# A change to a kernel

A Trainium2 kernel in raw Bass. Each change is traced through the code before it is run; then its result is given, and at the end why.

## The inputs

From the reference program:

~~~python
kernel_name = 'mk_hybrid_d1_jaxref_r8_f259c6'
~~~

The reference program's inputs, by name, type and shape:

~~~text
L0_attn_a_x: float32 [16, 256, 128]
L0_attn_a_head_dim_mask: int32 [128]
L0_attn_a_w_q: float32 [128, 128]
L0_attn_a_w_k: float32 [128, 128]
L0_attn_a_w_v: float32 [128, 128]
L0_attn_a_w_o: float32 [128, 128]
L0_attn_b_attn_W: float32 [128, 384]
L0_attn_b_attn_b: float32 [384]
L0_attn_b_out_W: float32 [128, 128]
L0_attn_b_out_b: float32 [128]
L0_ffn_router_w: float32 [128, 8]
L0_ffn_w1: float32 [8, 128, 512]
L0_ffn_b1: float32 [8, 512]
L0_ffn_w2: float32 [8, 512, 128]
L0_ffn_b2: float32 [8, 128]
L0_ffn_sw1: float32 [128, 512]
L0_ffn_sb1: float32 [512]
L0_ffn_sw2: float32 [512, 128]
L0_ffn_sb2: float32 [128]
~~~

## The kernel

This version passes the check below. Parts that the changes do not touch are left out, as marked.

~~~python
import math
from contextlib import ExitStack
import concourse.bass as bass
from concourse import mybir
ALU = mybir.AluOpType
ACT = mybir.ActivationFunctionType
AX = mybir.AxisListType
F32 = mybir.dt.float32
BF16 = mybir.dt.bfloat16
F32R = mybir.dt.float32r
I32 = mybir.dt.int32
U32 = mybir.dt.uint32
P = 128
SEQS, SEQ, D = 16, 256, 128
T = SEQS * SEQ
NT = T // P
PAIRS = SEQS // 2
E, F = 8, 512
# ... lines 19 to 21 left out
CHUNKS = CAP // P // CH
NCH = E * CHUNKS
PIECES = T // (CH * P)
FRONT = (10, 10)
ITEMS = PIECES + NCH
# ... lines 27 to 40 left out
HEADS, HD = 16, 8
# ... lines 42 to 45 left out
LEAD, SECOND, PLACED = 5, 8, 5
LIMITS, GATES = 7, 14
START = 4
# ... lines 49 to 60 left out
def valid(pair):
    return 0 <= pair < PAIRS
# ... lines 63 to 67 left out
def build(nc, x_in, hd_mask, w_q, w_k, w_v, w_o, attn_W, attn_b, out_W, out_b, router_w,
          w1, b1, w2, b2, sw1, sb1, sw2, sb2, out):
    with ExitStack() as ctx:
        def sb(name, shape, dt=F32):
            return ctx.enter_context(nc.sbuf_tensor(name, shape, dt))
        def sem(name):
            return ctx.enter_context(nc.semaphore(name))
# ... lines 75 to 78 left out
        bank = [ctx.enter_context(nc.psum_tensor(f"bank{k}", [P, 512], F32)) for k in range(8)]
        ident = sb("ident", [P, P])
        before = sb("before", [P, P], BF16)
# ... lines 82 to 95 left out
        bias_rows = sb("bias_rows", [38, P]); bias_T = sb("bias_T", [P, 38])
# ... lines 97 to 146 left out
        S = Signals()
        S.const_pool = sem("const_pool")
        S.const_dve = sem("const_dve")
        S.x_head = sem("x_head")
        S.x_second = sem("x_second")
        S.x_tail = sem("x_tail")
        S.w_in = sem("w_in")
        S.wqkv_in = sem("wqkv_in")
        S.w_moe_in = sem("w_moe_in")
        S.bias_in = sem("bias_in")
        S.bias_tr = sem("bias_tr")
        S.bias_set = sem("bias_set")
        S.w_tr = sem("w_tr")
        S.w_trs = sem("w_trs")
        S.wfold_mm = sem("wfold_mm")
        S.wfold = sem("wfold")
        S.zero_set = sem("zero_set")
        S.slots_zeroed = sem("slots_zeroed")
        S.rows_zeroed = sem("rows_zeroed")
        S.bdk_zeroed = sem("bdk_zeroed")
        S.key_mask = sem("key_mask")
        S.key_mask_in = sem("key_mask_in")
        S.query_mask = sem("query_mask")
        S.query_mask_out = sem("query_mask_out")
        S.ln_stats = sem("ln_stats")
        S.ln_mv = sem("ln_mv")
        S.ln_ve = sem("ln_ve")
        S.ln_rstd = sem("ln_rstd")
        S.xn_ready = sem("xn_ready")
        S.xn_tr = sem("xn_tr")
        S.xnT_ready = sem("xnT_ready")
        S.gv_done = sem("gv_done")
        S.gT_ready = sem("gT_ready")
        S.v_ready = sem("v_ready")
        S.scores_done = sem("scores_done")
        S.max_ready = sem("max_ready")
        S.probs_ready = sem("probs_ready")
        S.probs_tr = sem("probs_tr")
        S.pT_ready = sem("pT_ready")
        S.y_done = sem("y_done")
        S.rsum_ready = sem("rsum_ready")
        S.attn_added = sem("attn_added")
        S.ln2_stats = sem("ln2_stats")
        S.ln2_mv = sem("ln2_mv")
        S.ln2_ve = sem("ln2_ve")
        S.ln2_rstd = sem("ln2_rstd")
        S.ln_nb = sem("ln_nb")
        S.ln2_nb = sem("ln2_nb")
        S.ln_nm = sem("ln_nm")
        S.ln2_nm = sem("ln2_nm")
        S.xn2_ready = sem("xn2_ready")
        S.xn2_tr = sem("xn2_tr")
        S.xn2T_ready = sem("xn2T_ready")
        S.logits_done = sem("logits_done")
        S.lead = sem("lead")
        S.exped = sem("exped")
        S.second = sem("second")
        S.counts_done = sem("counts_done")
        S.placed = sem("placed")
        S.limits = sem("limits")
        S.gated = sem("gated")
        S.slots1 = sem("slots1")
        S.slots2_even = sem("slots2_even")
        S.slots2_odd = sem("slots2_odd")
        S.xg_used = sem("xg_used")
        S.row_set = sem("row_set")
        S.xT_hi = sem("xT_hi")
        S.xT_ready = sem("xT_ready")
        S.w1_hi = sem("w1_hi")
        S.sw1_split = sem("sw1_split")
        S.w1_split = sem("w1_split")
        S.bias_added = sem("bias_added")
        S.h_done = sem("h_done")
        S.h_ready = sem("h_ready")
        S.yo_done = sem("yo_done")
        S.yo_ready = sem("yo_ready")
        S.w1_in0 = sem("w1_in0")
        S.w1_in1 = sem("w1_in1")
        S.y_in0 = sem("y_in0")
        S.y_in1 = sem("y_in1")
        S.comb = sem("comb")
        S.y_used = sem("y_used")
        S.tail_scaled = sem("tail_scaled")
        S.diag_set = sem("diag_set")
        S.tail_mm = sem("tail_mm")
        S.tail_half_dve = sem("tail_half_dve")
        S.tail_dve = sem("tail_dve")
        S.stored = sem("stored")
        S.wb_in = sem("wb_in")
        S.init_b = sem("init_b")
        S.tb_done = sem("tb_done")
        S.tb_ready = sem("tb_ready")
        S.qk_done = sem("qk_done")
        S.qk32_ready = sem("qk32_ready")
        S.vb_done = sem("vb_done")
        S.vb_ready = sem("vb_ready")
        S.hilo_hi = sem("hilo_hi")
        S.hilo_done = sem("hilo_done")
        S.qks_stored0 = sem("qks_stored0")
        S.qks_stored1 = sem("qks_stored1")
        S.bdk_in0 = sem("bdk_in0")
        S.bdk_in1 = sem("bdk_in1")
        S.qc_in0 = sem("qc_in0")
        S.qc_in1 = sem("qc_in1")
        S.a_done = sem("a_done")
        S.amax_done = sem("amax_done")
        S.negT_done = sem("negT_done")
        S.neg_set = sem("neg_set")
        S.c_done = sem("c_done")
        S.exp_done = sem("exp_done")
        S.aff_done = sem("aff_done")
        S.pv_done = sem("pv_done")
        S.ot_ready = sem("ot_ready")
        S.otr_done = sem("otr_done")
        S.osum_ready = sem("osum_ready")
        S.on_ready = sem("on_ready")
        S.onT_done = sem("onT_done")
        S.onT_ready = sem("onT_ready")
        S.pr_done = sem("pr_done")
        S.xb_added = sem("xb_added")
        S.ob_added = sem("ob_added")
        S.v_set = sem("v_set")
# ... lines 269 to 292 left out
        def _(sp):
# ... lines 294 to 314 left out
            def weights(ge):
                h, e = ge % 2, ge % E
                sm = (S.w1_in0, S.w1_in1)[h]
                if ge >= 2:
                    l, last = (ge - 2) // E, CHUNKS * ((ge - 2) % E) + CHUNKS - 1
                    sp.wait_ge(S.yo_done, item_of_chunk(l, last) + 1)
# ... lines 321 to 416 left out
        def _(pool):
# ... lines 418 to 498 left out
            def dispatch(l, k):
                q, c, j = k // 8, k % 8 // 4, k % 4
                n, t = PAIRS * l + q, 4 * q + j
                if k % 4 == 0:
                    if c == 0:
                        pool.wait_ge(S.placed, PLACED * (n + 1))
# ... lines 505 to 527 left out
            def attn_a():
# ... lines 529 to 546 left out
                for i in range(2, PAIRS):
                    n = 2 * i
                    if i > 2:
                        pool.wait_ge(S.probs_tr, n + 1)
                        row()
                        pool.wait_ge(S.gv_done, min(n + 3, SEQS))
# ... lines 553 to 557 left out
                    pool.wait_ge(S.gv_done, min(n + 4, SEQS))
# ... lines 559 to 580 left out
            def causal(t, par, g):
                U = 2 * GRP * t + GRP * par + g
                first = pt[:, g % 2, 0:2, :].rearrange("p u (j q) -> p (u j) q", j=2)[:, :, 0:P]
                second = pt[:, g % 2, 2, :].rearrange("p (j q) -> p j q", j=4)
# ... lines 585 to 632 left out
        def _(pe):
# ... lines 634 to 645 left out
            pe.matmul(bank[2][:, P:2 * P], wT[:, 2, :], wo_m[:, :], start=True, stop=True).then_inc(S.wfold_mm, 1)
            RT_, GV_, KK_, SC_, PT_, Y_, R_ = bank[0], bank[1], bank[2], bank[3:5], bank[5], bank[6], bank[7]
# ... lines 648 to 673 left out
            def a_probs_transpose(n):
                par = n % 2
                pe.wait_ge(S.probs_ready, n + 1)
                need(pe, S.pT_ready, n)
                for kt in range(2):
                    for q in range(2):
                        m = pe.transpose(PT_[:, kt * SEQ + q * P:kt * SEQ + (q + 1) * P], probs[:, par, q, kt * P:(kt + 1) * P], ident[:, :])
                m.then_inc(S.probs_tr, 1)
            def a_values(n):
                par = n % 2
                pe.wait_ge(S.pT_ready, n + 1)
# ... lines 685 to 691 left out
            def r_transpose(n):
                t = 4 * (n % PAIRS)
                pe.wait_ge(S.xn2_ready, n + 1)
                if n == 0:
                    pe.wait_ge(S.bias_set, 1)
                need(pe, S.lead, LEAD * (n - 1) + 2)
                for j in range(4):
                    m = pe.transpose(R_[:, j * P:(j + 1) * P], xr[:, t + j, 0:D], ident[:, :])
                m.then_inc(S.xn2_tr, 1)
            def r_logits(n):
                t = 4 * (n % PAIRS)
                pe.wait_ge(S.xn2T_ready, n + 1)
                for j in range(4):
                    m = pe.matmul(R_[:, j * E:(j + 1) * E], xnT_all[:, (t + j) * P:(t + j + 1) * P], router[:, :], start=True, stop=True)
                m.then_inc(S.logits_done, 1)
            def counts(n, bk):
                q = n % PAIRS
                pe.wait_ge(S.second, SECOND * (n + 1))
                need(pe, S.placed, PLACED * (n - 1) + 1)
                kk, old, new = counted(bk), acc[:, (n + 1) % 2, :], acc[:, n % 2, :]
                mk = MK[:, 4 * q:4 * q + 4, :].unsqueeze(2).broadcast_to([P, 4, 2, 2 * E])
                pe.matmul(kk.rearrange("p t k e -> p t (k e)"), ones_bf[:, :], base_row[:, :].unsqueeze(1).broadcast_to([P, 4, 32]),
                          start=True, stop=False)
                pe.matmul(kk, before[:, :], mk, start=False, stop=False)
                if q > 0:
                    pe.matmul(kk.rearrange("p t k e -> p (t k) e"), ones_bf[:, :], old.unsqueeze(1).broadcast_to([P, 8, 2 * E]),
                              start=False, stop=False)
                pe.matmul(kk[:, :, 1, 0:E], ones_bf[:, :], new[:, E:2 * E].unsqueeze(1).broadcast_to([P, 4, E]), start=False, stop=False)
                for s in range(1, 4):
                    m = pe.matmul(kk[:, s:4], ones_bf[:, :], mk[:, 0:4 - s], start=False, stop=(s == 3))
                if q == PAIRS - 1:
                    m = pe.matmul(bk[:, 384:400], ones_bf[:, :], new, start=True, stop=True)
                m.then_inc(S.counts_done, 1)
            def attn_a_pair(i):
                n = 2 * i
                if valid(i):
# ... lines 728 to 733 stand in the diff
                    a_values(n)
                if 0 <= n + 3 < SEQS:
                    a_transpose(n + 3)
                if valid(i - 2):
                    counts(i - 2, KK_)
                if valid(i):
                    a_probs_transpose(n + 1)
                if 0 <= n + 2 < SEQS:
# ... lines 742 to 747 stand in the diff
                    r_logits(i - 1)
                if valid(i):
# ... lines 750 to 760 stand in the diff
                if piece_of(l, w) is not None:
                    wt = sw1_hl
                    pe.wait_ge(S.sw1_split, 2)
                else:
                    ge, c = E * l + (w - FRONT[l]) // CHUNKS, w - FRONT[l]
# ... lines 766 to 771 left out
                if w < 2 and l == 0:
                    if w == 0:
                        pe.wait_ge(S.gT_ready, SEQS)
                        pe.wait_ge(S.v_ready, SEQS)
                    else:
                        pe.wait_ge(S.placed, PLACED * (PAIRS - 3) + 1)
                        pe.wait_ge(S.probs_ready, SEQS - 1)
                if w < 2 and l == 1:
                    pe.wait_ge((S.amax_done, S.exp_done)[w], 3 * GRP * SEQS)
# ... lines 781 to 786 left out
            def second_mm(l, w):
                n = ITEMS * l + w
                if piece_of(l, w) is not None:
                    wt = sw2_s
                    pe.wait_ge(S.w_moe_in, 16 * 4)
                else:
                    wt = w2_s[(E * l + (w - FRONT[l]) // CHUNKS) % 2]
                pe.wait_ge(S.h_ready, n + 1)
                need(pe, S.yo_ready, n - 1)
                if w == 0:
                    pe.wait_ge((S.probs_ready, S.ot_ready)[l], SEQS)
                elif w == 1:
                    pe.wait_ge((S.attn_added, S.xb_added)[l], SEQS)
                elif w == 4:
                    pe.wait_ge(S.lead, LEAD * (PAIRS * (l + 1) - 1) + 2)
                for j in range(CH):
                    for f in range(FT):
                        m = pe.matmul(yb(w, l)[:, j * P:(j + 1) * P], hT[:, w % 2, f, j * P:(j + 1) * P], wt[:, f, :],
# ... lines 805 to 824 stand in the diff
                if k == 0:
                    if g == 0:
                        pe.wait_ge((S.qc_in0, S.qc_in1)[par], 64 * t + 64)
                        pe.wait_ge((S.bdk_in0, S.bdk_in1)[par], 16 * 12 * (t + 1))
# ... lines 829 to 841 left out
            def neg_transpose(t, par, g):
# ... lines 843 to 845 left out
                pe.transpose(MB[:, 0:P], negp[:, g % 2, :], ident[:, :]).then_inc(S.negT_done, 1)
# ... lines 847 to 922 left out
            def attn_b_pair(i):
                for h in range(2):
                    for g in range(GRP):
# ... lines 926 to 928 left out
                        if valid(g1[0]):
                            if g == 3 and h == 0 and valid(i - 3):
                                pe.wait_ge(S.placed, PLACED * (PAIRS + i - 3) + 1)
# ... lines 932 to 950 left out
                        if g == 2:
# ... lines 952 to 955 left out
                            if valid(i - 2) and h == 0:
                                r_transpose(PAIRS + i - 2)
                            if valid(i - 2) and h == 1:
                                r_logits(PAIRS + i - 2)
                            if valid(i - 3) and h == 0:
                                pe.wait_ge(S.neg_set, min(2 * GRP * i + g, GRP * SEQS))
                                counts(PAIRS + i - 3, MB)
                        if i == -1 and h == 0 and g == 2:
                            first_mm(0, ITEMS - 1)
                            pe.wait_ge(S.vb_ready, 1)
                            second_mm(0, ITEMS - 2)
                            pe.wait_ge(S.qk32_ready, 1)
                            second_mm(0, ITEMS - 1)
                            pe.wait_ge(S.yo_ready, ITEMS)
                        t, par, gg = shifted_group(i, h, g, -GRP)
                        if g == 3 and valid(t):
                            if valid(i - 2):
                                if h == 0:
                                    pe.wait_ge(S.xn2T_ready, PAIRS + i - 1)
                                else:
                                    pe.wait_ge(S.lead, LEAD * (PAIRS + i - 2) + 2)
                            o_back(t, par)
            def attn_b_end():
# ... lines 979 to 990 left out
                r_transpose(n - 1)
                counts(n - 2, MB)
# ... lines 993 to 996 left out
                r_logits(n - 1)
# ... lines 998 to 1000 left out
                first_mm(1, 0)
                first_mm(1, 1)
                second_mm(1, 0)
                counts(n - 1, MB)
                pe.wait_ge(S.on_ready, SEQS)
                r_transpose(n)
                first_mm(1, 2)
                r_logits(n)
                second_mm(1, 1)
# ... lines 1010 to 1016 stand in the diff
            for i in range(-1, PAIRS):
                attn_b_pair(i)
            attn_b_end()
            moe(1, START, ITEMS)
            second_mm(1, ITEMS - 1)
            pe.wait_ge(S.diag_set, 16)
            pe.wait_ge(S.limits, LIMITS * LAYERS)
            pe.wait_ge(S.xT_ready, ITEMS * LAYERS)
            pe.wait_ge(S.h_ready, ITEMS * LAYERS - 1)
# ... lines 1026 to 1034 left out
        def _(act):
# ... lines 1036 to 1039 left out
            act.dma_start(router[:, :], router_w).then_inc(S.bias_in, 16)
            act.dma_start(bias_rows[0:E * FT, :], b1.rearrange("e (f p) -> (e f) p", p=P)).then_inc(S.bias_in, 16)
            act.dma_start(bias_rows[E * FT:E * FT + FT, :], sb1.rearrange("(f p) -> f p", p=P)).then_inc(S.bias_in, 16)
            qkv_b = attn_b.rearrange("(h c d) -> c h d", c=3, d=8)
            act.dma_start(bias_rows[36:37, :], qkv_b[0:1].rearrange("c h d -> c h d")).then_inc(S.bias_in, 16)
            act.dma_start(bias_rows[37:38, :], qkv_b[1:2].rearrange("c h d -> c h d")).then_inc(S.bias_in, 16)
            act.wait_ge(S.wfold_mm, 1)
            act.activation(m_qk[:, :], bank[2][:, 0:P], ACT.Copy, scale=float(D) ** -0.5)
            act.activation(m_vo[:, :], bank[2][:, P:2 * P], ACT.Copy).then_inc(S.wfold, 1)
            RT_, GV_, SC_, PT_, R_ = bank[0], bank[1], bank[3:5], bank[5], bank[7]
            def xnT_copy(n):
# ... lines 1051 to 1053 left out
                act.activation(xnT[:, n % 2, :], RT_[:, 0:SEQ], ACT.Copy).then_inc(S.xnT_ready, 1)
            def v_copy(n):
                need(act, S.y_done, n - 1)
                act.activation(v_s[:, n % 2, :, :].rearrange("p a d -> p (a d)"), GV_[:, SEQ:2 * SEQ], ACT.Copy).then_inc(S.v_ready, 1)
# ... lines 1058 to 1065 left out
            def g_copy(n):
                act.wait_ge(S.gv_done, n + 1)
                need(act, S.scores_done, n)
                act.activation(gT[:, :], GV_[:, 0:SEQ], ACT.Copy).then_inc(S.gT_ready, 1)
            def p_copy(n):
                act.wait_ge(S.probs_tr, n + 1)
                need(act, S.y_done, n)
                act.activation(pT[:, :, :].rearrange("p a k -> p (a k)"), PT_[:, :], ACT.Copy).then_inc(S.pT_ready, 1)
            def r_copy(n):
                act.wait_ge(S.xn2_tr, n + 1)
                t = 4 * (n % PAIRS)
                act.activation(xnT_all[:, t * P:(t + 4) * P], R_[:, :], ACT.Copy).then_inc(S.xn2T_ready, 1)
            def gate_exps(n):
                q = n % PAIRS
                act.wait_ge(S.lead, LEAD * n + 2)
                act.activation(G[:, 4 * q:4 * q + 4, :], S_[:, :, :], ACT.Exp).then_inc(S.exped, 1)
            def attn_a_pair(i):
                n = 2 * i
                if valid(i):
                    p_copy(n)
                if 0 <= n + 2 < SEQS:
                    g_copy(n + 2)
                if 0 <= n + 1 < SEQS:
                    exps(n + 1)
                if 0 <= n + 2 < SEQS:
                    v_copy(n + 2)
                if 0 <= n + 3 < SEQS:
                    xnT_copy(n + 3)
                if valid(i):
# ... lines 1095 to 1100 stand in the diff
                    exps(n + 2)
                if valid(i - 1):
                    gate_exps(i - 1)
                if 0 <= n + 3 < SEQS:
# ... lines 1105 to 1116 stand in the diff
                b0 = E * FT if p is not None else FT * ((w - FRONT[l]) // CHUNKS)
                act.wait_ge(S.h_done, n + 1)
                need(act, S.yo_done, n - 1)
                for f in range(FT):
# ... lines 1121 to 1126 stand in the diff
                act.wait_ge(S.slots2_odd, 256 * (l + 1))
                if l == 0:
                    act.wait_ge(S.slots_zeroed, 16)
                    act.wait_ge(S.rows_zeroed, 16)
                by_block = x_slots[0:CH * P, :].rearrange("(i r) d -> r i d", r=BLK)
                g = NCH * l
# ... lines 1133 to 1147 stand in the diff
                            diagonal(k)
                    if l == 1 and w in TAIL_SCALE:
                        for q in TAIL_SCALE[w]:
                            scale_tail(q)
            def diagonal(k):
                t = 4 * BY_PE + k // 2
                act.wait_ge(S.gated, GATES * LAYERS)
                act.activation(diag(k), ident[:, :], ACT.Copy, scale=gate[:, k % 2, t:t + 1]).then_inc(S.diag_set, 1)
            def scale_tail(q):
                act.wait_ge(y_back[q], 32)
                act.wait_ge(S.gated, GATES * LAYERS)
                for t in range(4 * q, 4 * q + 4):
                    a = act.activation(y_all[:, 1, t, :], y_all[:, 1, t, :], ACT.Copy, scale=gate[:, 1, t:t + 1])
                a.then_inc(S.tail_scaled, 1)
            AB, CB, OB, MB, XB, ZB = bank[0:2], bank[2:4], bank[4], bank[5], bank[6], bank[7]
            def o_copy(t, par):
# ... lines 1164 to 1166 left out
                act.activation(oT[:, 0:2, :].rearrange("p g t -> p (g t)"), OB[:, :], ACT.Copy).then_inc(S.ot_ready, 1)
            def on_copy(t, par):
# ... lines 1169 to 1171 left out
                act.activation(onT[:, :], XB[:, 0:SEQ], ACT.Copy).then_inc(S.onT_ready, 1)
            def first_rows():
                rows = qk_rows[0].rearrange("(g r) a b t -> r g a b t", g=GRP)
                act.wait_ge(S.qks_stored0, 16)
                for k in range(BY_SP, 12):
                    part, j = divmod(k, 4)
                    act.dma_start(bdk[32 * part + HD * j:32 * part + HD * j + HD, 0, :, j, :].bitcast(F32),
                                  rows[HD * j:HD * j + HD, :, part % 2, 1, :]).then_inc(S.bdk_in0, 16)
                for part in range(3):
                    act.dma_start(qc[32 * part:32 * part + 32, 0, :, :].bitcast(F32), rows[:, :, part // 2, 0, :]).then_inc(S.qc_in0, 16)
            def bt_copy(t, par):
# ... lines 1183 to 1185 left out
                act.activation(xnT[:, par, :], ZB[:, 0:SEQ], ACT.Copy).then_inc(S.tb_ready, 1)
            def qk_bias(t, par):
# ... lines 1188 to 1190 left out
                act.activation(qk32[:, 0, :], XB[:, 0:SEQ], ACT.Identity, bias=bq_s[:, 0:1], scale=HD ** -0.5)
                act.activation(qk32[:, 1, :], XB[:, SEQ:2 * SEQ], ACT.Identity, bias=bias_T[:, 37:38]).then_inc(S.qk32_ready, 1)
            def neg_copy(t, par, g):
                U = 2 * GRP * t + GRP * par + g
                act.wait_ge(S.negT_done, U + 1)
                act.activation(qc[96:P, par, g, 0:P], MB[96:P, 0:P], ACT.Copy)
                act.activation(qc[96:P, par, g, P:SEQ], MB[64:96, 0:P], ACT.Copy).then_inc(S.neg_set, 1)
# ... lines 1198 to 1211 left out
            def norms_b(q):
                act.wait_ge(S.ln_nb, q)
                act.wait_ge(S.tb_done, 2 * q)
                for j in range(4):
                    a = act.activation(xn[:, j, :], x[:, 4 * q + j, :], ACT.Identity, bias=nb[:, j:j + 1],
                                       scale=rstd[:, 4 * q + j:4 * q + j + 1])
                a.then_inc(S.xn_ready, 1)
            def norms_r(q):
# ... lines 1220 to 1224 left out
                for j in range(4):
                    a = act.activation(xr[:, 4 * q + j, 0:D], x[:, 4 * q + j, :], ACT.Identity, bias=nb2[:, j:j + 1],
                                       scale=rstd2[:, j:j + 1])
                a.then_inc(S.xn2_ready, 1)
            def attn_b_pair(i):
                for h in range(2):
                    for g in range(GRP):
# ... lines 1232 to 1241 left out
                        if i == -1 and h == 0 and g == 2:
                            silus(0, ITEMS - 1)
                            first_rows()
                        if g == 3 and h == 0 and valid(i - 2):
                            r_copy(PAIRS + i - 2)
# ... lines 1247 to 1254 left out
                        if g == 3 and h == 1 and valid(i - 2):
                            gate_exps(PAIRS + i - 2)
# ... lines 1257 to 1261 left out
            def attn_b_end():
# ... lines 1263 to 1267 left out
                r_copy(n - 1)
                o_copy(t, 1)
                gate_exps(n - 1)
                on_copy(t, 1)
                silus(1, 0)
                silus(1, 1)
                r_copy(n)
# ... lines 1275 to 1281 stand in the diff
            attn_b_end()
            moe(1, START, ITEMS)
        @block.vector
        def _(dve):
            dve.memset(mask_f[:, :], 0.0).then_inc(S.const_dve, 1)
            dve.memset(xg_all[:, :], 0.0).then_inc(S.zero_set, 1)
            SC_, Y_, R_ = bank[3:5], bank[6], bank[7]
# ... lines 1289 to 1316 left out
            def norm_r(n, j):
                t = 4 * (n % PAIRS) + j
                if j == 0:
                    if n == PAIRS:
                        dve.wait_ge(S.slots1, 512)
                        dve.wait_ge(S.slots2_even, 256)
                        dve.wait_ge(S.slots2_odd, 256)
                    dve.wait_ge(S.ln2_rstd, n + 1)
                a = dve.tensor_scalar(xr[:, t, 0:D], x[:, t, :], mv2[:, j, 0:1], rstd2[:, j:j + 1], ALU.subtract, ALU.mult)
                if j == 3:
                    a.then_inc(S.xn2_ready, 1)
# ... lines 1328 to 1330 left out
            logits = R_[:, 0:4 * E].rearrange("p (t e) -> p t e", t=4)
            def lead(n, k):
                q, done = n % PAIRS, LEAD * n + k
                if k == 0:
                    dve.wait_ge(S.logits_done, n + 1)
                    dve.tensor_reduce(r1[:, :], logits, AX.X, ALU.max).then_inc(S.lead, 1)
                    return
                dve.wait_ge(S.lead, done)
                if k == 1:
                    need(dve, S.exped, n)
                    dve.tensor_tensor(S_[:, :, :], logits, over_e(r1[:, :]), ALU.subtract).then_inc(S.lead, 1)
                elif k == 2:
                    dve.scalar_tensor_tensor(out=t1[:, :, :], in0=S_[:, :, :], scalar=0.0, in1=rev_b, op0=ALU.is_ge, op1=ALU.mult
                                             ).then_inc(S.lead, 1)
                elif k == 3:
                    dve.tensor_reduce(r2[:, :], t1[:, :, :], AX.X, ALU.max).then_inc(S.lead, 1)
                else:
                    dve.tensor_tensor(MK[:, 4 * q:4 * q + 4, E:2 * E], t1[:, :, :], over_e(r2[:, :]), ALU.is_equal).then_inc(S.lead, 1)
            def second(n, k):
                q, done = n % PAIRS, SECOND * n + k
                mk = MK[:, 4 * q:4 * q + 4, :]
                if k == 0:
                    dve.wait_ge(S.exped, n + 1)
                    dve.wait_ge(S.lead, LEAD * (n + 1))
                    dve.scalar_tensor_tensor(out=t2[:, :, :], in0=mk[:, :, E:2 * E], scalar=0.5, in1=G[:, 4 * q:4 * q + 4, :],
                                             op0=ALU.is_lt, op1=ALU.mult).then_inc(S.second, 1)
                    return
                dve.wait_ge(S.second, done)
                if k == 1:
                    dve.tensor_reduce(r3[:, :], t2[:, :, :], AX.X, ALU.max).then_inc(S.second, 1)
                elif k == 2:
                    dve.tensor_tensor(t3[:, :, :], t2[:, :, :], over_e(r3[:, :]), ALU.is_equal).then_inc(S.second, 1)
                elif k == 3:
                    dve.tensor_tensor(t3[:, :, :], t3[:, :, :], rev_b, ALU.mult).then_inc(S.second, 1)
                elif k == 4:
                    dve.tensor_reduce(r4[:, :], t3[:, :, :], AX.X, ALU.max).then_inc(S.second, 1)
                elif k == 5:
                    dve.tensor_tensor(mk[:, :, 0:E], t3[:, :, :], over_e(r4[:, :]), ALU.is_equal).then_inc(S.second, 1)
                elif k == 6:
                    dve.tensor_reduce(cnt[:, :], mk.rearrange("p t e -> p e t"), AX.X, ALU.add).then_inc(S.second, 1)
                else:
                    need(dve, S.counts_done, n)
                    new, old = acc[:, n % 2, :], acc[:, (n + 1) % 2, :]
                    if q == 0:
                        dve.tensor_copy(new, cnt[:, :]).then_inc(S.second, 1)
                    else:
                        dve.tensor_tensor(new, old, cnt[:, :], ALU.add).then_inc(S.second, 1)
            def placed(n, k, bk):
                q, done = n % PAIRS, PLACED * n + k
                rr = RR[:, 4 * q:4 * q + 4, :]
                if k == 0:
                    dve.wait_ge(S.counts_done, n + 1)
                    mk = MK[:, 4 * q:4 * q + 4, :].unsqueeze(2).broadcast_to([P, 4, 2, 2 * E])
                    dve.tensor_tensor(sel[:, :, :, :], mk, counted(bk), ALU.mult).then_inc(S.placed, 1)
                    return
                dve.wait_ge(S.placed, min(done, PLACED * n + 3))
                if k == 1:
                    dve.tensor_reduce(rr.rearrange("p t r -> p (t r)"), sel[:, :, :, :].rearrange("p t k (c e) -> p (t k c) e", c=2),
                                      AX.X, ALU.add).then_inc(S.placed, 1)
                elif k == 2:
                    dve.tensor_scalar(far[:, :, :], rr[:, :, 2:4], float(CAP), FAR, ALU.is_ge, ALU.mult).then_inc(S.placed, 1)
                elif k == 3:
                    dve.scalar_tensor_tensor(out=slot_u[:, 0, 4 * q:4 * q + 4], in0=rr[:, :, 0], scalar=-1.0, in1=far[:, :, 0],
                                             op0=ALU.mult, op1=ALU.add).then_inc(S.placed, 1)
                else:
                    dve.tensor_tensor(slot_u[:, 1, 4 * q:4 * q + 4], rr[:, :, 1], far[:, :, 1], ALU.add).then_inc(S.placed, 1)
# ... lines 1397 to 1424 left out
            def gates(l, k):
# ... lines 1426 to 1445 left out
                elif k == 7:
                    dve.scalar_tensor_tensor(out=gk[:, 0, :], in0=RR[:, :, 3], scalar=float(CAP), in1=gk[:, 0, :], op0=ALU.is_lt, op1=ALU.mult)
                    a = dve.scalar_tensor_tensor(out=es[:, :], in0=RR[:, :, 0], scalar=-1.0, in1=es[:, :], op0=ALU.mult, op1=ALU.is_ge)
                elif k == 8:
                    a = dve.tensor_tensor(gk[:, 1, :], gk[:, 1, :], es[:, :], ALU.mult)
                elif k == 9:
                    a = dve.tensor_tensor(gk[:, :, :], gk[:, :, :], zs[:, :].unsqueeze(1).broadcast_to([P, 2, NT]), ALU.mult)
                elif k == 10:
                    a = dve.tensor_tensor(den[:, :], gk[:, 0, :], gk[:, 1, :], ALU.add)
                elif k == 11:
                    a = dve.tensor_scalar(den[:, :], den[:, :], TINY, None, ALU.max)
                elif k == 12:
# ... lines 1458 to 1461 left out
            def maxes(n):
                par = n % 2
                dve.wait_ge(S.scores_done, n + 1)
                dve.tensor_reduce(negmax[:, par, :], SC_[par][:, :].rearrange("p (q k) -> p q k", q=2), AX.X, ALU.max,
                                  negate=True).then_inc(S.max_ready, 1)
# ... lines 1467 to 1469 left out
            def add_attn(n):
                dve.wait_ge(S.y_done, n + 1)
                dve.wait_ge(S.rsum_ready, n + 1)
                for q in range(2):
                    xs = x[:, 2 * n + q, :]
                    a = dve.scalar_tensor_tensor(out=xs, in0=Y_[:, q * P:(q + 1) * P], scalar=rsum[:, n % 2, q:q + 1], in1=xs,
                                                 op0=ALU.mult, op1=ALU.add)
                a.then_inc(S.attn_added, 1)
            def split_sw1():
                dve.wait_ge(S.w_moe_in, 16 * 4)
                dve.tensor_copy(sw1_hl[:, 0, :], sw1_s[:, :]).then_inc(S.sw1_split, 1)
                dve.wait_ge(S.sw1_split, 1)
                dve.tensor_tensor(sw1_hl[:, 1, :], sw1_s[:, :], sw1_hl[:, 0, :].bitcast(F32), ALU.subtract).then_inc(S.sw1_split, 1)
            def x_split(l, w):
                n, p = ITEMS * l + w, piece_of(l, w)
                need(dve, S.h_done, n - 1)
                if p is not None:
                    dve.wait_ge(S.xn2T_ready, PAIRS * l + p // 2 + 1)
                    src = xnT_all[:, CH * P * p:CH * P * (p + 1)]
                else:
                    c = w - FRONT[l]
                    g = NCH * l + c
                    dve.wait_ge(gat[g % RING], 16 * CHUNK_LOADS * (g // RING + 1))
                    dve.transpose(x_cols[:, c % 2, :], xg[:, g % RING, :, :].rearrange("p i e -> p (i e)")).then_inc(S.xg_used, 1)
                    dve.wait_ge(S.xg_used, g + 1)
                    src = x_cols[:, c % 2, :]
                dve.tensor_copy(xT_hl[:, w % 2, 0, :], src).then_inc(S.xT_hi, 1)
                dve.wait_ge(S.xT_hi, n + 1)
                dve.tensor_tensor(xT_hl[:, w % 2, 1, :], src, xT_hl[:, w % 2, 0, :].bitcast(F32), ALU.subtract).then_inc(S.xT_ready, 1)
            def attn_a_pair(i):
                n = 2 * i
# ... lines 1501 to 1515 stand in the diff
                    dve.wait_ge((S.x_head, S.x_second)[i + 2], 16)
                    stats(i + 2, i + 3)
                if i == -1:
                    dve.wait_ge(S.xn_tr, 2)
# ... lines 1520 to 1525 left out
                if 0 <= n + 2 < SEQS:
                    maxes(n + 2)
# ... lines 1528 to 1531 left out
                for j in range(LEAD):
                    if led:
                        lead(i - 1, j)
                    if valid(i + 2) and i >= 0 and j < 4:
                        if j == 0:
                            need(dve, S.xn_tr, 2 * i + 4)
# ... lines 1538 to 1570 stand in the diff
                    dve.tensor_copy(wT[:, :, :].rearrange("p a d -> p (a d)"), bank[1][:, 0:3 * P]).then_inc(S.w_trs, 1)
                    dve.wait_ge(S.w_in, 16 * 2)
                    dve.tensor_copy(mask_f[:, :], mask_i[:, :]).then_inc(S.const_dve, 1)
                    dve.wait_ge(S.const_dve, 2)
                    dve.tensor_scalar(wo_m[:, :], wo[:, :], mask_f[:, 0:1], None, ALU.mult).then_inc(S.w_trs, 1)
                    for j in range(4):
                        norm(0, 1, j)
                attn_a_pair(i)
            def bias_add(l, q):
                xs = x[:, 4 * q:4 * q + 4, :]
                dve.scalar_tensor_tensor(out=xs, in0=sb2_b[:, :].unsqueeze(1).broadcast_to([P, 4, D]),
                                         scalar=SHARED_SCALE, in1=xs, op0=ALU.mult, op1=ALU.add).then_inc(S.bias_added, 1)
            def w1_split(ge):
                h = ge % 2
                dve.wait_ge((S.w1_in0, S.w1_in1)[h], 32 * (ge // 2 + 1))
                if ge >= 2:
                    l, last = (ge - 2) // E, CHUNKS * ((ge - 2) % E) + CHUNKS - 1
                    dve.wait_ge(S.h_done, item_of_chunk(l, last) + 1)
# ... lines 1589 to 1600 left out
            def y_copy(l, w):
                n, p = ITEMS * l + w, piece_of(l, w)
                rows = yb(w, l)[:, 0:CH * P].rearrange("p (a d) -> p a d", a=CH)
                dve.wait_ge(S.yo_done, n + 1)
                if p is not None:
                    dve.wait_ge(S.bias_added, PAIRS * l + p // 2 + 1)
                    xs = x[:, CH * p:CH * p + CH, :]
                    dve.scalar_tensor_tensor(out=xs, in0=rows, scalar=SHARED_SCALE, in1=xs, op0=ALU.mult, op1=ALU.add
                                             ).then_inc(S.yo_ready, 1)
                    return
                c = w - FRONT[l]
                g = NCH * l + c
                need(dve, sca[g % RING], 32 * (g // RING))
                e = c // CHUNKS
# ... lines 1615 to 1643 stand in the diff
                    if l == 0 and w == ITEMS - 3:
                        combine(0, 0)
                        combine(0, 1)
                        stats_b(0)
                    if c % CHUNKS == 3 and 0 <= c < NCH - CHUNKS:
                        w1_split(E * l + c // CHUNKS + 1)
                    if w > 0 and c != -1:
                        y_copy(l, w - 1)
                    if l == 1 and w == ITEMS - 2:
                        tail_add(0)
                        tail_half(2)
                    if l == 1 and w == ITEMS - 1:
# ... lines 1656 to 1660 left out
                    if w < FRONT[l] and w % 2 == 0:
                        bias_add(l, w // 2)
# ... lines 1663 to 1665 left out
                    elif w == (5, 6)[l]:
                        w1_split(E * l)
                    if c in (21, 26, 31) and 5 + (c - 21) // 5 >= (FRONT[l] + 1) // 2:
                        bias_add(l, 5 + (c - 21) // 5)
                    if 5 <= c < 5 + GATES:
                        gates(l, c - 5)
                    if l == 0 and w == ITEMS - 2:
# ... lines 1673 to 1681 left out
            def tail_add(q):
# ... lines 1683 to 1687 left out
                else:
                    dve.wait_ge(S.yo_ready, ITEMS * LAYERS)
# ... lines 1690 to 1730 left out
            def divide(t, par):
# ... lines 1732 to 1735 left out
                dve.reciprocal(osum[:, :, :].rearrange("p q h -> p (q h)"), o[:, :, HD]).then_inc(S.osum_ready, 1)
# ... lines 1737 to 1753 left out
            def attn_b_pair(i):
                for h in range(2):
                    for g in range(GRP):
# ... lines 1757 to 1760 left out
                        if again and g < 2:
                            second(PAIRS + i - 3, 4 * g)
                        if again and g == 3:
                            placed(PAIRS + i - 3, 1, MB)
# ... lines 1765 to 1770 left out
                        if first:
                            lead(PAIRS + i - 2, 0)
                        if valid(i):
                            max_b(i, h, g, 1)
                        if again and g < 2:
                            second(PAIRS + i - 3, 4 * g + 1)
                        if again and g == 3:
                            placed(PAIRS + i - 3, 2, MB)
                        if first:
                            lead(PAIRS + i - 2, 1)
                        if valid(i):
                            max_b(i, h, g, 2)
                        if again and g < 2:
                            second(PAIRS + i - 3, 4 * g + 2)
                        if again and g == 3:
                            placed(PAIRS + i - 3, 3, MB)
                            placed(PAIRS + i - 3, 4, MB)
                        if first:
                            lead(PAIRS + i - 2, 2)
                        if h == 0 and g in (1, 3) and valid(i + 2):
                            combine(i + 2, g // 2)
                        if again and g < 2:
                            second(PAIRS + i - 3, 4 * g + 3)
# ... lines 1794 to 1797 left out
                        if i == -1 and h == 0 and g == 2:
                            y_copy(0, ITEMS - 2)
                            y_copy(0, ITEMS - 1)
                        if again and g == 2:
                            placed(PAIRS + i - 3, 0, MB)
                        if g == 3 and h == 1 and valid(i - 1):
                            dve.wait_ge(S.xb_added, 2 * i)
                            stats2(i - 1, 0)
                            stats2(i - 1, 1)
                        if first:
                            lead(PAIRS + i - 2, 3)
# ... lines 1809 to 1814 stand in the diff
                    second(n - 2, k)
                divide(t, 0)
                for k in range(3, SECOND):
                    second(n - 2, k)
                for j in range(4):
                    norm_r(n - 1, j)
                x_split(1, 0)
                add_out(t, 0)
                for k in range(PLACED):
                    placed(n - 2, k, MB)
                divide(t, 1)
                for k in range(LEAD):
                    lead(n - 1, k)
                x_split(1, 1)
                add_out(t, 1)
                dve.wait_ge(S.xb_added, SEQS)
# ... lines 1831 to 1833 left out
                for k in range(SECOND):
                    second(n - 1, k)
                for j in range(4):
                    norm_r(n, j)
                x_split(1, 2)
                for k in range(PLACED):
                    placed(n - 1, k, MB)
                bias_add(1, 0)
                y_copy(1, 0)
                for k in range(LEAD):
                    lead(n, k)
                x_split(1, 3)
                for k in range(SECOND):
                    second(n, k)
                bias_add(1, 1)
                y_copy(1, 1)
                x_split(1, 4)
# ... lines 1851 to 1857 stand in the diff
                attn_b_pair(i)
            attn_b_end()
            moe(1, START, ITEMS)
            tail_half(5)
            tail_add(4)
            y_copy(1, ITEMS - 1)
# ... lines 1864 to 1868 left out
def kernel(**inputs):
# ... lines 1870 to 1878 left out
    out = nc.dram_tensor("out_x", (SEQS, SEQ, D), F32, kind="ExternalOutput").ap()
# ... lines 1880 to 1882 left out
~~~

## The check

Each version is built for the chip and then run in the instruction-level simulator with its race detector on. The run must end, and the outputs must be finite and agree with the reference within bounds. A version can fail by a data race, a semaphore race, a deadlock, NaN or inf, wrong values, a read of memory that it has not written, or a refusal by the build. The simulator fills memory that was never written with NaN and refuses most reads of bytes that still belong to an earlier tile. The race detector takes semaphore waits and drains, with what follows from them, as order. Queue order serves between TensorE's matmuls and transposes, except in the row-tile case below; on another engine it does not order a compute instruction's write after an earlier compute instruction's read, whatever the distance. It also counts as data races, when nothing orders them, two engines on one PSUM bank and 32-partition quadrant, reads included; two matmuls from different row tiles of one tiling mode into one bank and quadrant; and two Pool instructions in which different Q7 cores both read or both write the same 16 partitions, the cores being counted from each operand's start partition. A wait on an engine's compute instruction covers its earlier compute instructions. Most reads of SBUF or PSUM bytes last written under another tensor's name are refused, padding included.

## Change 1, to the kernel above

~~~diff
--- before.py
+++ after.py
@@ -728,6 +728,8 @@
                     a_probs_transpose(n)
                 if 0 <= n + 1 < SEQS:
                     a_scores(n + 1)
+                if i == PAIRS - 1:
+                    first_mm(0, 0)
                 if 0 <= n + 2 < SEQS:
                     a_project(n + 2)
                 if valid(i):
@@ -742,6 +744,8 @@
                     a_scores(n + 2)
                 if valid(i - 1):
                     r_transpose(i - 1)
+                if i == PAIRS - 1:
+                    first_mm(0, 1)
                 if 0 <= n + 3 < SEQS:
                     a_project(n + 3)
                 if valid(i - 1):
@@ -750,11 +754,6 @@
                     a_values(n + 1)
                 if 0 <= n + 4 < SEQS:
                     a_transpose(n + 4)
-            for i in range(-2, PAIRS):
-                attn_a_pair(i)
-                if i == -1:
-                    pe.wait_ge(S.bias_in, 16 * 5)
-                    pe.transpose(R_[:, 0:38], bias_rows[:, :], ident[0:38, 0:38]).then_inc(S.bias_tr, 1)
             HB = bank[0:4]
             def first_mm(l, w):
                 n = ITEMS * l + w
@@ -805,20 +804,27 @@
                                       start=(f == 0), stop=(f == FT - 1))
                 m.then_inc(S.yo_done, 1)
             def moe(l, start, upto):
-                last = PAIRS * (l + 1) - 1
                 for w in range(start, upto):
-                    c = w - FRONT[l]
                     first_mm(l, w)
-                    if l == 0 and w == 1:
-                        r_logits(last)
                     if w > 0:
                         second_mm(l, w - 1)
-                    if l == 0 and w == 0:
-                        pe.wait_ge(S.pT_ready, SEQS)
-                        counts(last - 1, bank[5])
-                        r_transpose(last)
-                    elif l == 0 and w == 2:
-                        counts(last, bank[5])
+            def attn_a_end():
+                last = PAIRS - 1
+                second_mm(0, 0)
+                first_mm(0, 2)
+                pe.wait_ge(S.pT_ready, SEQS)
+                counts(last - 1, bank[5])
+                r_transpose(last)
+                second_mm(0, 1)
+                r_logits(last)
+                first_mm(0, 3)
+                second_mm(0, 2)
+                counts(last, bank[5])
+            for i in range(-2, PAIRS):
+                attn_a_pair(i)
+                if i == -1:
+                    pe.wait_ge(S.bias_in, 16 * 5)
+                    pe.transpose(R_[:, 0:38], bias_rows[:, :], ident[0:38, 0:38]).then_inc(S.bias_tr, 1)
             AB, CB, OB, MB, XB, ZB = bank[0:2], bank[2:4], bank[4], bank[5], bank[6], bank[7]
             def pass1(t, par, g, k):
                 U = 2 * GRP * t + GRP * par + g
@@ -1010,7 +1016,8 @@
                 first_mm(1, 3)
                 second_mm(1, 2)
                 counts(n, MB)
-            moe(0, 0, ITEMS - 1)
+            attn_a_end()
+            moe(0, START, ITEMS - 1)
             keep_busy(8)
             pe.wait_ge(S.yo_ready, ITEMS - 2)
             pe.wait_ge(S.init_b, 1)
@@ -1095,6 +1102,8 @@
                     p_copy(n + 1)
                 if valid(i - 1):
                     r_copy(i - 1)
+                if i == PAIRS - 1:
+                    silus(0, 0)
                 if 0 <= n + 3 < SEQS:
                     g_copy(n + 3)
                 if 0 <= n + 2 < SEQS:
@@ -1105,12 +1114,6 @@
                     v_copy(n + 3)
                 if 0 <= n + 4 < SEQS:
                     xnT_copy(n + 4)
-            for i in range(-2, PAIRS):
-                attn_a_pair(i)
-                if i == -1:
-                    act.wait_ge(S.bias_tr, 1)
-                    act.activation(bias_T[:, :], R_[:, 0:38], ACT.Copy).then_inc(S.bias_set, 1)
-            act.activation(bq_s[:, :], bias_T[:, 36:37], ACT.Copy, scale=HD ** -0.5)
             HB = bank[0:4]
             def silus(l, w):
                 n, p = ITEMS * l + w, piece_of(l, w)
@@ -1121,6 +1124,12 @@
                     a = act.activation(hT[:, w % 2, f, :], HB[2 * (w % 2) + f // 2][:, (f % 2) * 256:(f % 2) * 256 + 256],
                                        ACT.Silu, bias=bias_T[:, b0 + f:b0 + f + 1])
                 a.then_inc(S.h_ready, 1)
+            for i in range(-2, PAIRS):
+                attn_a_pair(i)
+                if i == -1:
+                    act.wait_ge(S.bias_tr, 1)
+                    act.activation(bias_T[:, :], R_[:, 0:38], ACT.Copy).then_inc(S.bias_set, 1)
+            act.activation(bq_s[:, :], bias_T[:, 36:37], ACT.Copy, scale=HD ** -0.5)
             def first_chunk(l):
                 act.wait_ge(S.slots1, 512 * (l + 1))
                 act.wait_ge(S.slots2_even, 256 * (l + 1))
@@ -1133,15 +1142,10 @@
                 for b in range(BY_SP_FIRST, D // BLK):
                     act.dma_start(xg[BLK * b:BLK * b + BLK, g % RING, :, :], by_block[:, :, BLK * b:BLK * b + BLK]).then_inc(gat[g % RING], 16)
             def moe(l, start, upto):
-                last = PAIRS * (l + 1) - 1
                 for w in range(start, upto):
                     if w == FRONT[l]:
                         first_chunk(l)
                     silus(l, w)
-                    if l == 0 and w == 0:
-                        r_copy(last)
-                    elif l == 0 and w == 1:
-                        gate_exps(last)
                     c = w - FRONT[l] - 24
                     if l == 1 and 0 <= c < 8:
                         for k in range(2 * c, 2 * c + 2):
@@ -1275,7 +1279,12 @@
                 gate_exps(n)
                 silus(1, 2)
                 silus(1, 3)
-            moe(0, 0, ITEMS - 1)
+            silus(0, 1)
+            r_copy(PAIRS - 1)
+            silus(0, 2)
+            gate_exps(PAIRS - 1)
+            silus(0, 3)
+            moe(0, START, ITEMS - 1)
             act.wait_ge(S.init_b, 1)
             for i in range(-1, PAIRS):
                 attn_b_pair(i)
@@ -1501,15 +1510,15 @@
                 routed, led = valid(i - 2), valid(i - 1)
                 if valid(i):
                     inverse_sums(n)
-                if 0 <= n + 1 < SEQS:
-                    maxes(n + 1)
                 if valid(i):
                     add_attn(n)
-                for j in range(PLACED):
+                if routed:
+                    placed(i - 2, 0, bank[2])
+                for j in range(1, PLACED):
                     if routed:
                         placed(i - 2, j, bank[2])
-                    if led and j < 4:
-                        norm_r(i - 1, j)
+                    if led:
+                        norm_r(i - 1, j - 1)
                 if i == 0:
                     stats(4, 5)
                 if i < 0:
@@ -1538,33 +1547,32 @@
                         norm(i + 2, i + 3, j)
                 if i == -1:
                     stats(3, 4)
+                if valid(i):
+                    add_attn(n + 1)
                 if led:
                     second(i - 1, 0)
-                    second(i - 1, 1)
                 if valid(i):
                     stats2(i, 0)
                 if led:
-                    second(i - 1, 2)
-                    second(i - 1, 3)
-                if i == PAIRS - 2:
-                    split_sw1()
-                if i == PAIRS - 1:
-                    x_split(0, 0)
-                    x_split(0, 1)
-                if valid(i):
-                    add_attn(n + 1)
-                if led:
-                    second(i - 1, 4)
+                    second(i - 1, 1)
                 if valid(i):
                     dve.wait_ge(S.attn_added, n + 2)
                     stats2(i, 1)
                 if led:
-                    second(i - 1, 5)
+                    second(i - 1, 2)
+                if 0 <= n + 3 < SEQS:
+                    maxes(n + 3)
                 if valid(i):
                     stats2_end(i)
-                if led:
-                    second(i - 1, 6)
-                    second(i - 1, 7)
+                for j in range(3, SECOND):
+                    if led:
+                        second(i - 1, j)
+                if i == PAIRS - 3:
+                    split_sw1()
+                if i == PAIRS - 2:
+                    x_split(0, 0)
+                if i == PAIRS - 1:
+                    x_split(0, 1)
             for i in range(-2, PAIRS):
                 if i == -1:
                     dve.wait_ge(S.w_tr, 1)
@@ -1615,29 +1623,14 @@
                 dve.tensor_tensor(yo[:, g % RING, :, :], rows, b2_b[:, e:e + 1, :].broadcast_to([P, CH, D]), ALU.add
                                   ).then_inc(S.yo_ready, 1)
             def moe(l, start, upto):
-                last = PAIRS * (l + 1) - 1
                 for w in range(start, upto):
                     c = w - FRONT[l]
-                    if l == 0 and w == 0:
-                        for j in range(4):
-                            norm_r(last, j)
                     if c == -1:
                         y_copy(l, w - 1)
-                    if w + 1 < ITEMS and not (l == 0 and w == 0):
+                    if w + 1 < ITEMS:
                         x_split(l, w + 1)
                         if 0 <= c + 1 < NCH:
                             rows_of(l, c + 1)
-                    if l == 0 and w == 1:
-                        for k in range(PLACED):
-                            placed(last - 1, k, bank[5])
-                        for k in range(LEAD):
-                            lead(last, k)
-                    elif l == 0 and w == 2:
-                        for k in range(SECOND):
-                            second(last, k)
-                    elif l == 0 and w == 3:
-                        for k in range(PLACED):
-                            placed(last, k, bank[5])
                     if l == 1 and w == ITEMS - 2:
                         tail_half(0)
                         tail_half(1)
@@ -1809,6 +1802,26 @@
                             lead(PAIRS + i - 2, 4)
                         if g == 3 and h == 1 and valid(i - 1):
                             stats2_end(PAIRS + i - 1)
+            def attn_a_end():
+                last = PAIRS - 1
+                for j in range(4):
+                    norm_r(last, j)
+                x_split(0, 2)
+                for k in range(PLACED):
+                    placed(last - 1, k, bank[5])
+                bias_add(0, 0)
+                y_copy(0, 0)
+                for k in range(LEAD):
+                    lead(last, k)
+                x_split(0, 3)
+                for k in range(SECOND):
+                    second(last, k)
+                y_copy(0, 1)
+                bias_add(0, 1)
+                x_split(0, 4)
+                for k in range(PLACED):
+                    placed(last, k, bank[5])
+                y_copy(0, 2)
             def attn_b_end():
                 t, n = PAIRS - 1, 2 * PAIRS - 1
                 for k in range(3):
@@ -1851,7 +1864,8 @@
                 for k in range(PLACED):
                     placed(n, k, MB)
                 y_copy(1, 2)
-            moe(0, 0, ITEMS - 1)
+            attn_a_end()
+            moe(0, START, ITEMS - 1)
             dve.wait_ge(S.wb_in, 16 * WB_LOADS)
             dve.wait_ge(S.init_b, 1)
             for i in range(-1, PAIRS):
~~~

### Trace

1. The diff, hunk by hunk:
   - PE `attn_a_pair`: at `i == PAIRS - 1`, `first_mm(0, 0)` goes after `a_scores(n + 1)` (banks 0, 1) and `first_mm(0, 1)` after `r_transpose(i - 1)` (banks 2, 3).
   - PE: the pair loop moves below the definitions. `moe` loses its layer-0 specials, `attn_a_end` issues `first_mm(0, 2)`, `first_mm(0, 3)` and `second_mm` of items 0 to 2 with `counts` and `r_transpose`, and `moe(0, START, ...)` follows.
   - ACT: `silus(0, 0)` goes after `r_copy(i - 1)` at i = 7. The loop moves below `silus`; `silus(0, 1..3)`, `r_copy(7)` and `gate_exps(7)` are listed before `moe(0, START, ...)`.
   - DVE `attn_a_pair`: `maxes(n + 1)` becomes a late `maxes(n + 3)`; `placed` and `norm_r` shift by one; `add_attn(n + 1)` moves up. `split_sw1` moves to i = 5, `x_split(0, 0)` to i = 6, and `x_split(0, 1)` stays in i = 7 but at its end.
   - DVE: `moe` specials are removed, and `attn_a_end` is added with `x_split(0, 2..4)`, `placed`, `lead`, `second`, `bias_add`, `y_copy`.

2. Moved maxes: is each n still covered once, in order? Pair i gives `maxes(n + 2)` then `maxes(n + 3)`. i = -1 (n = -2) gives 0 and 1; i = 3 (n = 6) gives 8 and 9; i = 6 (n = 12) gives 14 and 15; i = 7 gives 16 and 17, which the guards drop. All 16 are present in rising order.

3. Can the late `maxes(n + 3)` stall? It waits `scores_done >= n + 4`. PE issues `a_scores(n + 3)` early in pair i + 1, after `a_probs_transpose(n + 2)`, which waits `probs_ready >= n + 3`. That exponential depends on `maxes(n + 2)`, already done in the middle of DVE pair i. The rest of PE pair i needs `norm_r(i - 1)`, `norm(i + 2)` and `add_attn(n)`, all ahead of it on DVE. The write into `negmax[:, par]` follows `exps(n + 1)`, because that same PE wait covers ACT's earlier work. No cycle arises from the printed lines.

4. Does `first_mm(0, 0)` take banks 0 and 1 safely? It waits `gT_ready >= 16` and `v_ready >= 16`. On ACT, `xnT_copy(15)`, `g_copy(15)` and `v_copy(15)` all fall in pair 6, so the bank 0 and bank 1 readers are over. Its weights need `sw1_split >= 2`, set at DVE i = 5. Its operand is slot 0 of `xT_hl`, written by `x_split(0, 0)` at the end of DVE i = 6. That split waits `xn2T_ready >= 1`, long met, and `need(dve, S.h_done, -1)` asks for nothing. This item is supplied before DVE enters pair 7.

5. `first_mm(0, 1)` takes banks 2 and 3. It waits `placed >= 5 * 5 + 1 = 26`, which is `placed(5, 0)`, the reader of `counts(5, KK_)` in bank 2, and `probs_ready >= 15`, which is `exps(14)` on bank 3. `placed(5, 0)` is early in DVE pair 7, after `add_attn(14)`, and needs `counts_done >= 6`. PE has issued `a_values(14)` and `counts(5, KK_)` before `first_mm(0, 1)`. The banks are therefore ordered and these two waits can be met.

6. Who supplies the moving operand of `first_mm(0, 1)`? Item 1 uses `w % 2 = 1`, slot 1 of `xT_hl`. The only earlier writer is `x_split(0, 1)`, which raises `xT_hi` to 2 and `xT_ready` to 2. The exact wait line in `first_mm` is among lines left out, but these semaphores are the visible handshake for `xT_hl`.

7. Where does DVE reach `x_split(0, 1)`? In pair 7 the printed order is: `inverse_sums(14)`, `add_attn(14)`, `placed(5, 0)`, `placed(5, 1..4)` with `norm_r(6, 0..3)`, then the `lead(6, j)` loop, `add_attn(15)`, `second(6, 0..)`, `stats2`, `stats2_end`, and only then `if i == PAIRS - 1: x_split(0, 1)`.

8. Does anything in that list need PE work issued after `first_mm(0, 1)`? `lead(6, 0)` starts with `dve.wait_ge(S.logits_done, n + 1)`, which is 7. The seventh increment belongs to `r_logits(6)`. In PE pair 7 the order is `r_transpose(6)`, `first_mm(0, 1)`, no `a_project(17)`, `r_logits(6)`, `a_values(15)`. `r_logits(6)` therefore stands behind the item. Before that point `logits_done` counts only pairs 0 to 5, value 6.

9. Second link, independent of the first: `add_attn(15)` waits `y_done >= 16`, whose sixteenth increment is `a_values(15)`. That also stands behind `first_mm(0, 1)` on PE and ahead of `x_split(0, 1)` on DVE.

10. Can a queue slip past the blockage? The Trainium skill's PSUM page says TensorE matmuls start and complete in program order; only weight loads are pulled ahead. VectorE is strict FIFO on the same page. PE holds at `xT_ready` (or `xT_hi`) for item 1 with value 1, and DVE holds at `logits_done` with value 6. ACT cannot help: it increments neither semaphore.

11. Was this cycle absent before? The old `first_mm(0, 1)` came in `moe(0, 0, ...)`, after all of pair 7 on PE, so `r_logits(6)` and `a_values(15)` were ahead of it. `x_split(0, 1)` at DVE i = 7 was then early enough. The new placement reverses that relation.

12. Remaining places. `silus(0, 0)` on ACT waits `h_done >= 1`, from `first_mm(0, 0)`, which step 4 supplies. The tails agree: `x_split(0, 2)` needs `h_done >= 1`, and `x_split(0, 3)` needs `h_done >= 2`. PE `counts(6, bank[5])` keeps its `pT_ready >= 16` wait. `second_mm(0, 0)` waits `probs_ready >= 16` and `h_ready >= 1`. None of these is reached past the cycle on DVE and PE.

13. Weighing: the bank reuse of steps 4 and 5 is ordered. The circle of steps 6 to 9 is fixed by program order on two in-order queues: item 1's matmul needs `x_split(0, 1)`, which stands behind `lead(6, 0)`, which needs `r_logits(6)`, which stands behind item 1's matmul. It closes on every schedule. The forecast is a hang in the last pair of the first attention layer, with the one reservation that the wait line in `first_mm` is not printed.

Verdict before the run: it deadlocks (chance of passing: 3 in 100).

### Result

The version deadlocked.

~~~text
DeadlockException: Deadlock detected!
simulate(): machine quiescent with 14 timeline(s) still parked — deadlock:
  Core 0: PE waits for DVE, DVE waits for PE.
  Core 0: PE is stuck at I-2772 (EventSemaphore, just before kernel.py:783): xT_ready (Sem166) is 1 and must be >= 2. DVE I-11050 (TensorTensor, kernel.py:1507) would add 1, but comes 28 instructions after I-11005, where DVE is stuck; 110 more instructions would add to it.
  Core 0: DVE is stuck at I-11005 (TensorReduce, kernel.py:1345): logits_done (Sem152) is 6 and m
~~~

## Trying a fix

Steps 6 to 9 found it: PE holds in `first_mm(0, 1)` with `xT_ready` 1 of 2, and DVE holds in `lead(6, 0)` with `logits_done` 6; the required count is cut, and the code asks for 7. The split under `i == PAIRS - 1` must precede both pair-7 holds; pair 6 keeps the early matmul.

~~~diff
--- before.py
+++ after.py
@@ -1572,5 +1572,4 @@
                 if i == PAIRS - 2:
                     x_split(0, 0)
-                if i == PAIRS - 1:
                     x_split(0, 1)
             for i in range(-2, PAIRS):
~~~

At i = 6 the split needs only `xn2T_ready` 1 and its own `xT_hi` 2, and slot 1 has no earlier visible reader. `first_mm(0, 1)` then passes, followed by `r_logits(6)` and `a_values(15)`, which free DVE. The counts of `attn_a_end` line up across PE, ACT and DVE. What remains is an unprinted alias of slot 1 or a second fault in the new tail, which the hang kept from running; both look less likely than a pass. Chance of passing: 85 in 100.

The patched version passed the check.

The pass confirms that `first_mm(0, 1)` can stay early in PE's pair 7 once DVE supplies its operand in pair 6; the patched version was not run on a chip. This cures the fault and weakens no wait. It gives up the change's staggering of the two splits over pairs 6 and 7. Another likely place is DVE's pair 7 before the `lead` loop. The forecast's `xn2T_ready` 1 rests on the left-out `piece_of`.

## Why change 1 failed

The rule is in the code: each engine takes its own instructions in program order, and a semaphore wait ends only when its increments arrive, so a producer may not stand behind a wait whose increment itself stands behind the consumer's wait for that producer. Before the change, PE finished all of pair 7 ahead of item 1. A chip would hang too (not run); the Trainium skill's page on debugging hangs names an unsatisfiable set of semaphore waits as a cause.

The trace in hindsight. Steps 7 and 8 decided it.

Step 12 overstates with "None of these is reached past the cycle". `silus(0, 0)` needs `first_mm(0, 0)`, which PE issues before the blocked item, so ACT can likely run it (not run).

Step 6 inferred the wait from left-out lines of `first_mm`; the message confirms it as `xT_ready`, which also settles the "(or `xT_hi`)" of step 10 and the reservation of step 13. Step 9 rests on the left-out body of `a_values` for `y_done`. Its link through `add_attn(15)` is not named by the message; the patched version removes it as well, so no run tested it alone. Step 12's `need` thresholds rest on a left-out definition.

To carry over. When a consumer is hoisted on one engine's queue, list what now stands behind it there, and check that its producer on the other engine waits for none of that, directly or through an instruction ahead of it. Here `logits_done` and `y_done` both had to be followed.
